# A change to a kernel

A Trainium2 kernel in raw Bass for eight cores. Each change is traced through the code before it is run; then its result is given, and at the end why.

## The inputs

From the reference program:

~~~python
kernel_name = 'mk_adj_resnorm_d2_adj_r2_e01957'
_drawn_inputs = setup_inputs
def setup_inputs(seed: int=0):
    np.random.seed(seed)
    _w = jnp.asarray
    def _rec_inputs():
        import jax
        import jax.numpy as jnp
        _gk = jax.random.key(seed)
        x = -0.0002928 + 1 * jax.random.normal(jax.random.fold_in(_gk, 1), (2048, 512), jnp.float32)
        _a = jax.random.bernoulli(jax.random.fold_in(_gk, 2), 0.000976562, (2048, 2048))
        _a = jnp.logical_or(_a, jnp.swapaxes(_a, -1, -2))
        _a = jnp.logical_or(_a, jnp.eye(2048, dtype=bool))
        _af = _a.astype(jnp.float32)
        adj = _af
        return (x, adj)
    x, adj = _rec_inputs()
    def _L0_gnn_setup():
        import jax, jax.numpy as jnp
        import numpy as np
        N = 2048
        D_IN = 512
        H = 16
        DH = D_IN // H
        ALPHA = 0.2
        MASK_VAL = -65500.0
        key = jax.random.key(seed)
        ks = jax.random.split(key, 7)
        x = jax.random.normal(ks[0], (N, D_IN), dtype=jnp.float32)
        adj = jax.random.randint(ks[1], (N, N), 0, 2).astype(jnp.float32)
        s = 1.0 / np.sqrt(D_IN)
        W_seq = jax.random.normal(ks[2], (D_IN, D_IN), dtype=jnp.float32) * s
        a1 = jax.random.normal(ks[3], (DH,), dtype=jnp.float32) / np.sqrt(DH)
        a2 = jax.random.normal(ks[4], (DH,), dtype=jnp.float32) / np.sqrt(DH)
        W_out = jax.random.normal(ks[5], (D_IN, D_IN), dtype=jnp.float32) * s
        b_out = jax.random.normal(ks[6], (D_IN,), dtype=jnp.float32) * 0.01
        return {'x': x, 'adj': adj, 'W_seq': W_seq, 'a1': a1, 'a2': a2, 'W_out': W_out, 'b_out': b_out}
    _L0_gnn_all = _L0_gnn_setup()
    _L0_gnn_in = {k: v for k, v in _L0_gnn_all.items() if k in ('W_seq', 'a1', 'a2', 'W_out', 'b_out')}
    del _L0_gnn_all
    def _L1_gnn_setup():
        import jax, jax.numpy as jnp
        import numpy as np
        N = 4096
        IN_FEATURES = 512
        OUT_FEATURES = 512
        key = jax.random.key(seed)
        k_x, k_adj, k_w, k_b = jax.random.split(key, 4)
        x = jax.random.normal(k_x, (N, IN_FEATURES), dtype=jnp.float32)
        adj = jax.random.uniform(k_adj, (N, N), dtype=jnp.float32)
        stdv = 1.0 / np.sqrt(OUT_FEATURES)
        weight = jax.random.uniform(k_w, (IN_FEATURES, OUT_FEATURES), dtype=jnp.float32, minval=-stdv, maxval=stdv)
        bias = jax.random.uniform(k_b, (OUT_FEATURES,), dtype=jnp.float32, minval=-stdv, maxval=stdv)
        return {'x': x, 'adj': adj, 'weight': weight, 'bias': bias}
    _L1_gnn_all = _L1_gnn_setup()
    _L1_gnn_in = {k: v for k, v in _L1_gnn_all.items() if k in ('weight', 'bias')}
    del _L1_gnn_all
    return {'x': x, 'adj': adj, 'L0_gnn_W_seq': _L0_gnn_in['W_seq'], 'L0_gnn_a1': _L0_gnn_in['a1'], 'L0_gnn_a2': _L0_gnn_in['a2'], 'L0_gnn_W_out': _L0_gnn_in['W_out'], 'L0_gnn_b_out': _L0_gnn_in['b_out'], 'L1_gnn_weight': _L1_gnn_in['weight'], 'L1_gnn_bias': _L1_gnn_in['bias']}
def setup_inputs(seed=0):
    import zlib
    import numpy as np
    out = dict(_drawn_inputs(seed))
    spreads = {}
    factors = {'L0_gnn_b_out': 3.896, 'L1_gnn_bias': 3.878}
    for name, (base, spread) in spreads.items():
        noise = np.random.default_rng([zlib.crc32(name.encode()), seed]).standard_normal(out[name].shape)
        drawn = base * np.exp(spread * noise) if base else spread * noise
        out[name] = jnp.asarray(drawn.astype(out[name].dtype))
    for name, factor in factors.items():
        out[name] = (out[name] * factor).astype(out[name].dtype)
    return out
~~~

## The kernel

This version passes the check below. Parts that the changes do not touch are left out, as marked.

~~~python
import numpy as np
import concourse.bass as bass
from concourse import mybir
from contextlib import ExitStack
P = 128
N = 2048
D = 512
H = 16
DH = D // H
T = N // P
KC = D // P
CORES = 8
OWN = N // CORES
OT = OWN // P
# ... lines 15 to 17 left out
RT = NR // P
# ... lines 19 to 28 left out
LONG = RT
SETS = RT + 1
BUFFERS = 4
ROW = N + K
ORDER = [0, 1, LONG] + list(range(2, RT))
FIRST_MIXED = 3
SUMS = 3
# ... lines 36 to 48 left out
HALVED = (0, 1, 2)
ROWS = 5
LONG_ROW = RT % ROWS
CB = BLOCK * P
# ... lines 53 to 62 left out
STEEP = 2.0 ** 40
UP = 64.0
# ... lines 65 to 70 left out
PARTS = ((0, 0), (0, 1), (1, 0))
fp32, fp16 = mybir.dt.float32, mybir.dt.float16
# ... lines 73 to 76 left out
def spread(ap, shape):
    return ap.to_broadcast(shape)
# ... lines 79 to 81 left out
    def sb(self, name, shape, dt):
        return self.ctx.enter_context(self.nc.sbuf_tensor(name, shape, dt))
    def pb(self, name, shape, dt):
        return self.ctx.enter_context(self.nc.psum_tensor(name, shape, dt))
    def sem(self, name):
        if (self.stage, name) not in self.sems:
            taken = self.again.pop() if self.again else self.nc.alloc_semaphore(f"{self.stage}_{name}")
            self.sems[self.stage, name] = taken
        return self.sems[self.stage, name]
# ... lines 91 to 97 left out
        self.idb = r.sb("idb", [P, P], fp16)
        self.w16 = [[r.sb(f"w_{m}{w}", [P, KC, D], fp16) for w in ("h", "l")] for m in ("out", "gcn")]
        self.bias = r.sb("bias", [P, 2, D], fp32)
        self.x1 = r.sb("x1_own", [P, OT, D], fp32)
# ... lines 102 to 116 left out
        self.before = r.sb("before", [P, P], fp16)
# ... lines 118 to 128 left out
        self.xr = self.aux[:, :, 0:D]
# ... lines 130 to 133 left out
        self.aux_listed_in = r.sem("aux_listed_in")
# ... lines 135 to 150 left out
def prepare(nc, kept, lists, io):
    with ExitStack() as ctx:
        r = Room(nc, ctx, "prepare", io)
        sb, pb, sem = r.sb, r.pb, r.sem
        sc = kept.sc
        xs, rows, idx = lists.xs, lists.rows, lists.idx
        xp = [sb(f"x{w}", [P, KC, 2, CB], fp16) for w in ("h", "l")]
# ... lines 158 to 188 left out
        before = lists.before
# ... lines 190 to 253 left out
        x_split = sem("x_split")
# ... lines 255 to 292 left out
        def _(sp):
# ... lines 294 to 323 left out
        def _(pool):
# ... lines 325 to 403 left out
        def _(act):
# ... lines 405 to 425 left out
            def count(t):
# ... lines 427 to 483 left out
        def _(dve):
            def x_low(b, parts=(0, 1)):
                halves = np.split(np.arange(CB), 2 if b in HALVED else 1)
# ... lines 487 to 598 left out
            nc.vector.scalar_tensor_tensor(wp16[1][:, :, D:WX], wa[:], UP, wp16[0][:, :, D:WX], ALU.mult,
                                           ALU.subtract).then_inc(wa_split, 1)
# ... lines 601 to 634 left out
            nc.vector.tensor_tensor(behind[:], lists.own_place[:], own_list[:, :, K], ALU.subtract).then_inc(list_step, 1)
# ... lines 636 to 638 left out
            nc.vector.tensor_tensor(chosen[:], spread(lists.one_to_eight[:][:, None, :], [P, 2 * CHUNKS[0], K]),
                                    spread(behind[:][:, :, None], [P, 2 * CHUNKS[0], K]), ALU.is_equal).then_inc(list_step, 1)
# ... lines 641 to 662 left out
        def _(pe):
            def x_tile(x, k, t):
                return xp[x][:, k, t // BLOCK % 2, t % BLOCK * P:(t % BLOCK + 1) * P]
            def project(t):
                b = t // BLOCK
                pe.wait_ge(x_split, splits(b) + 1 if b in HALVED and t % BLOCK < BLOCK // 2 else splits(b + 1))
# ... lines 669 to 763 left out
def attend_lists(nc, kept, lists, io):
    with ExitStack() as ctx:
        r = Room(nc, ctx, "lists", io)
        sb, pb, sem = r.sb, r.pb, r.sem
        nodes, idx = lists.nodes, lists.idx
        wh, wl = kept.w16[0]
# ... lines 770 to 779 left out
        top_s = sb("top_s", [P, SETS, H], fp32)
        scores16 = sb("scores16", [P, 2, SETS, 2, H], fp16)
# ... lines 782 to 786 left out
        rec = sb("rec", [P, 2, 2, H], fp32)
        ht = sb("ht", [P, 2, D], fp32)
        hp = sb("hp", [P, 2, 2, D], fp16)
        h_t = sb("h_t", [P, 2, 2, KC, P], fp16)
        y = sb("y", [P, 2, D], fp32)
# ... lines 792 to 797 stand in the diff
        rs = sb("rs", [P, 2, 1], fp32)
        shift = sb("shift", [P, 2, 1], fp32)
        consts = sb("consts", [P, 3], fp32)
        smax = sb("smax", [P, 2 * H], fp32)
        gmx = sb("gmx", [2 * H, 1], fp32)
        grow = sb("grow", [1, 2 * H], fp32)
        x1r = sb("x1r", [P, 2, D], fp32)
        xp = sb("xp", [P, 2, 2, D], fp16)
# ... lines 806 to 809 left out
        pacc = [pb(f"pacc{u}", [P, D], fp32) for u in range(SUMS)]
        scores_bank = pb("scores_bank", [P, BANK], fp32)
        ph = pb("ph", [P, 2, KC, P], fp16)
        pm = pb("pm", [P, D], fp32)
        pg = [pb(f"pg{u}", [P, 2, OWN], fp32) for u in range(2)]
        pden = pm[:, 0:RT * H].rearrange("p (t h) -> p t h", t=RT)
        longer_at = pm[:, RT * H:RT * H + 1]
        pmax = pm[:, RT * H + P:RT * H + 2 * P]
        expanded = scores_bank[:, 0:W * 2 * H].rearrange("p (c a h) -> p c a h", a=2, h=H)
        den = scores_bank[:, W * 2 * H:(W * 2 + SETS) * H].rearrange("p (s h) -> p s h", h=H)
        lists_out = pg[0][:].rearrange("p a n -> p (a n)")[:, 0:2 * W * COLUMNS].rearrange("p (c n) -> p c n", n=COLUMNS)
        long_sums = pacc[ORDER.index(LONG)][:, BANK // 2:BANK // 2 + 2]
        long_list = pacc[ORDER.index(LONG)][:, 0:CHUNKS[LONG] * COLUMNS].rearrange("p (c n) -> p c n", n=COLUMNS)
        turning = [ph[:].rearrange("p w k n -> p (w k) n"),
# ... lines 824 to 865 left out
        h_ready = sem("h_ready")
        h_high = sem("h_high")
        h_split = sem("h_split")
        h_turned = sem("h_turned")
        h_out = sem("h_out")
        mixed = sem("mixed")
        y_ready = sem("y_ready")
        y_neg = sem("y_neg")
        y_exp = sem("y_exp")
        y_elu = sem("y_elu")
        z_ready = sem("z_ready")
        stats_ready = sem("stats_ready")
        var_ready = sem("var_ready")
        consts_set = sem("consts_set")
# ... lines 880 to 885 stand in the diff
        sums_high = sem("sums_high")
        bias_loaded = sem("bias_loaded")
        sums_low = sem("sums_low")
        own_biased = sem("own_biased")
        own_mixed = sem("own_mixed")
# ... lines 891 to 897 left out
        SLOTS = range(SETS + 4)
# ... lines 899 to 901 left out
        own_out = pacc[0:OT]
        def edges_of(n):
            return CHUNKS[ORDER[n]]
# ... lines 905 to 910 left out
        def mixed_in(n):
            if n == FIRST_MIXED:
                return [t for t in range(RT) if ORDER.index(t) < n]
            return [t for t in range(RT) if ORDER.index(t) == n - 1 >= FIRST_MIXED]
        def mixed_later(n):
            return FIRST_MIXED <= n < HELPED[0]
        def bank(n):
# ... lines 918 to 923 stand in the diff
            sp.dma_start(lists.aux[:, 0:OT, :], io["aux"][0:OWN, :].rearrange("(t p) n -> p t n", p=P)
                         ).then_inc(lists.aux_own_in, 16)
            sp.dma_start(kept.bias[:].rearrange("p m n -> p (m n)"), io["biases"]).then_inc(bias_loaded, 16)
            for t in range(OT):
                sp.wait_ge(own_ready, t + 1)
                sp.dma_start(io["out"][t * P:(t + 1) * P, :], y_own[:, t]).then_inc(written, 16)
        @block.gpsimd
        def _(pool):
            def fetch(n):
                for k in range(edges_of(n)):
                    nc.gpsimd.indirect_dma_start(
                        nodes[:, n % BUFFERS, k, :], None, io["table"],
                        bass.IndirectOffsetOnAxis(ap=lists.edges[:, BASE[ORDER[n]] + k:BASE[ORDER[n]] + k + 1], axis=0)
# ... lines 937 to 942 left out
            def rstd(t):
                u = t % 2
                pool.wait_ge(var_ready, t + 1)
                if t >= 2:
                    pool.wait_ge(x1_ready, 2 * (t - 1))
                nc.gpsimd.tensor_tensor(ve[:, u], mv[:, u, 1:2], consts[:, 0:1], ALU.add).then_inc(rstd_step, 1)
                nc.gpsimd.tensor_tensor(neg[:, u], mv[:, u, 0:1], consts[:, 2:3], ALU.mult).then_inc(rstd_step, 1)
                pool.wait_ge(rstd_step, 3 * t + 1)
                nc.gpsimd.tensor_tensor(rs[:, u], ve[:, u], consts[:, 1:2], ALU.pow).then_inc(rstd_step, 1)
                pool.wait_ge(rstd_step, 3 * t + 3)
                nc.gpsimd.tensor_tensor(shift[:, u], neg[:, u], rs[:, u], ALU.mult).then_inc(rstd_ready, 1)
# ... lines 954 to 966 left out
            for n in range(SETS + RSTD_AT + 1):
                if n < SETS:
# ... lines 969 to 973 left out
                    elif ORDER[n] >= OT:
                        pool.wait_ge(listed_chunks, (1, 3, 4)[(ORDER[n] - OT) // 2])
                    fetch(n)
                for t in mixed_in(n - RSTD_AT):
# ... lines 978 to 980 left out
                if n == SETS + 2:
                    pool.wait_ge(x_split, OT)
                    for t in range(OT):
                        nc.gpsimd.tensor_tensor(kept.x1[:, t], kept.x1[:, t], kept.bias[:, 1, :], ALU.add).then_inc(own_biased, 1)
# ... lines 985 to 990 left out
        def _(act):
            def edge_exp(n):
# ... lines 993 to 995 left out
                nc.scalar.activation(el[:, n % 2, 0:edges_of(n)], es[:, n % 2, 0:edges_of(n)], ACT.Exp).then_inc(e_exp, 1)
            def keep_rows(s):
                j, c = TURNS.index(s), CHUNKS[s]
                act.wait_ge(rows_turned, j + 1)
                nc.scalar.activation(edge_rows[:, BASE[s]:BASE[s] + c, :], turning[j % 2][:, 0:c, :], ACT.Copy).then_inc(rows_ready, 1)
            def x1_high(t):
                u = t % 2
# ... lines 1003 to 1031 stand in the diff
            keep_rows(3)
            edge_exp(0)
            keep_rows(LONG)
            for n in SLOTS:
                if n - 1 == ORDER.index(LONG):
                    act.wait_ge(set_summed, n)
                    nc.scalar.activation(part[:, 0], bank(n - 1)[:], ACT.Copy).then_inc(part_high, 1)
                if mixed_later(n - 1):
                    for t in mixed_in(n - 1)[:-1]:
                        elu_exp(t)
                    for t in mixed_in(n):
                        high(t)
                    edge_exp(n + 1)
                    for t in mixed_in(n - 2):
                        x1_high(t)
# ... lines 1047 to 1052 stand in the diff
                    for t in mixed_in(n - 1):
                        elu_exp(t)
                for t in mixed_in(n):
                    high(t)
                if n < SETS:
                    for t in mixed_in(n - 1):
                        elu_exp(t)
                for t in early[:1]:
                    turned(t)
                if n + 1 < SETS:
# ... lines 1063 to 1068 left out
                if n == 1:
                    act.wait_ge(lists.aux_own_in, 16)
                    act.wait_ge(lists.aux_listed_in, 16 * (RT - OT))
                    act.wait_ge(long_masked, 1)
                    nc.scalar.activation(lists.from_own, lists.al, ACT.Copy).then_inc(al_high, 1)
                for t in mixed_in(n - 2):
                    x1_high(t)
                for t in late:
                    turned(t)
            for u in range(2):
# ... lines 1079 to 1082 left out
                nc.scalar.activation(kept.g16[0][:, 2 * u:2 * u + 2], pg[u][:], ACT.Copy).then_inc(sums_high, 1)
        @block.vector
        def _(dve):
            def guards(first, end):
# ... lines 1087 to 1092 left out
                nc.vector.tensor_tensor(top_s[:, first:end], lists.row_scores[:, first:end, 0],
                                        spread(kept.G[:, None, H:2 * H], shape), ALU.add).then_inc(guard_step, 1)
# ... lines 1095 to 1100 left out
                nc.vector.tensor_tensor(kept16[1], at, kept16[0], ALU.subtract).then_inc(guard_step, 1)
# ... lines 1102 to 1109 left out
            def list_chunks(j, first, count, found):
                at = 5 * j
                dve.wait_ge(list_out, j + 1)
                nc.vector.tensor_tensor(behind[:, 0:count], lists.place[:, 0:count], found[:, 0:count, K],
                                        ALU.subtract).then_inc(list_step, 1)
# ... lines 1115 to 1118 left out
                nc.vector.tensor_tensor(chosen[:, 0:count], spread(lists.one_to_eight[:][:, None, :], [P, count, K]),
                                        spread(behind[:, 0:count][:, :, None], [P, count, K]), ALU.is_equal).then_inc(list_step, 1)
                dve.wait_ge(list_step, at + 3)
                nc.vector.tensor_tensor(chosen[:, 0:count], chosen[:, 0:count], found[:, 0:count, 0:K], ALU.mult).then_inc(list_step, 1)
                dve.wait_ge(list_step, at + 4)
                nc.vector.tensor_reduce(column[:, 0:count], chosen[:, 0:count], AX.X, ALU.add).then_inc(list_step, 1)
# ... lines 1125 to 1143 left out
            def edge_low(n):
                u, c = n % 2, edges_of(n)
                dve.wait_ge(e_leaky, n + 1)
                nc.vector.tensor_tensor(es[:, u, 0:c], es[:, u, 0:c], expanded[:, 0:c, 1], ALU.subtract).then_inc(e_low, 1)
            def weigh(n, k):
# ... lines 1149 to 1151 left out
                nc.vector.tensor_tensor(at, at, spread(el[:, n % 2, k, :][:, :, None], [P, H, DH]),
                                        ALU.mult).then_inc(weighed, 1)
            def den_sum(t):
                if t == 0:
                    dve.wait_ge(den_summed, 1)
                    nc.vector.tensor_tensor(long_den[:], pden, spread(lists.unlisted[:][:, :, None], [P, RT, H]),
                                            ALU.add).then_inc(den_out, 1)
                    dve.wait_ge(den_out, 1)
                dve.wait_ge(den_ready, ORDER.index(t) + 1)
                nc.vector.scalar_tensor_tensor(rec[:, t % 2, 0], den[:, t], TINY, long_den[:, t], ALU.max, ALU.add).then_inc(den_added, 1)
            def den_rec(t):
                dve.wait_ge(den_added, t + 1)
                nc.vector.reciprocal(rec[:, t % 2, 1], rec[:, t % 2, 0]).then_inc(rec_made, 1)
            def normalise(t):
# ... lines 1166 to 1186 stand in the diff
                if t < OT:
                    dve.wait_ge(lists.aux_own_in, 16)
                else:
                    dve.wait_ge(lists.aux_listed_in, 16 * (RT - OT))
                if t >= 2:
                    dve.wait_ge(x1_ready, 2 * (t - 1))
                nc.vector.scalar_tensor_tensor(z[:, u], ye[:, u], -1.0, lists.xr[:, t, :], ALU.add,
                                               ALU.add).then_inc(z_ready, 1)
            def stats(t):
                dve.wait_ge(z_ready, t + 1)
                nc.vector.bn_stats(st[:, t % 2], z[:, t % 2]).then_inc(stats_ready, 1)
            def variance(t):
                dve.wait_ge(stats_ready, t + 1)
                nc.vector.bn_aggr(mv[:, t % 2], st[:, t % 2]).then_inc(var_ready, 1)
            def x_last(t):
# ... lines 1202 to 1211 stand in the diff
                                               ALU.is_gt, ALU.mult).then_inc(long_masked, 1)
                dve.wait_ge(long_masked, 1)
                nc.vector.max_index(found2[:], lists.eight_ones[:], lists.rest_ended).then_inc(long_searched, 1)
                dve.wait_ge(long_searched, 1)
                nc.vector.tensor_scalar(valid[:], found2[:, 0:LONG_K], float(N), None, ALU.is_lt).then_inc(long_step, 1)
# ... lines 1217 to 1246 left out
            def part_low(n):
# ... lines 1248 to 1250 left out
                nc.vector.tensor_tensor(den16[:, 1], den[:, LONG], den16[:, 0], ALU.subtract).then_inc(part_split, 1)
                dve.wait_ge(part_high, 1)
                nc.vector.tensor_tensor(part[:, 1], bank(n)[:], part[:, 0], ALU.subtract).then_inc(part_split, 1)
# ... lines 1254 to 1256 left out
            def do(step, tiles):
                for t in tiles:
                    step(t)
# ... lines 1260 to 1272 left out
            for n in SLOTS:
                after, now, norm = mixed_in(n - 1), mixed_in(n), mixed_in(n - 2)
                if n < FIRST_MIXED:
                    if n == 1:
                        guards(OT, SETS)
                    for k in range(edges_of(n)):
                        weigh(n, k)
                    if n < 2:
                        for t in range(*BATCHES[n + 1]):
                            spread_rows(t)
# ... lines 1283 to 1288 stand in the diff
                    do(den_sum, now)
                    do(den_rec, now)
                    do(normalise, now)
                    do(elu, after)
                    do(h_low, now)
                    do(add_x, after)
                    do(stats, after)
                    do(variance, after)
                    do(x_last, norm)
                    do(x_low, norm)
                    continue
                if mixed_later(n - 1):
                    weigh_some(n, 0)
                    do(biased, after[:-1])
# ... lines 1303 to 1311 left out
                    do(elu, after[:-1])
                    do(h_low, now)
                    edge_low(n + 1)
                    do(biased, after[-1:])
# ... lines 1316 to 1352 left out
            for u in range(2):
                dve.wait_ge(sums_high, u + 1)
                nc.vector.tensor_tensor(kept.g16[1][:, 2 * u:2 * u + 2], pg[u][:], kept.g16[0][:, 2 * u:2 * u + 2],
                                        ALU.subtract).then_inc(sums_low, 1)
            dve.wait_ge(own_biased, OT)
            for t in range(OT):
# ... lines 1359 to 1362 left out
                nc.vector.bn_stats(st_own[:, t], z_own[:, t]).then_inc(own_stats, 1)
                dve.wait_ge(own_stats, t + 1)
                nc.vector.bn_aggr(mv_own[:, t], st_own[:, t]).then_inc(own_var, 1)
# ... lines 1366 to 1370 left out
        def _(pe):
            def sum_edges(n, ks):
                last = None
                for k in ks:
# ... lines 1375 to 1377 left out
                    else:
                        pe.wait_ge(last_weighed, HELP * HELPED.index(n) + k - by_dve(n) + 1)
                    if k == 0:
                        pe.wait_ge(rows_ready, TURNS.index(s) + 1)
                        if n >= SUMS:
                            if ORDER[n - SUMS] == LONG:
                                pe.wait_ge(part_split, 3)
                            else:
                                pe.wait_ge(h_ready, ORDER[n - SUMS] + 1)
# ... lines 1387 to 1399 left out
            def list_rows(first, end, out):
                pe.wait_ge(spread_made, TURNS.index(end - 1) - OT + 1)
# ... lines 1402 to 1412 left out
            def expand(n):
                s = ORDER[n]
# ... lines 1415 to 1418 left out
                if n > FIRST_MIXED:
                    pe.wait_ge(den_added, len([t for m in range(n) for t in mixed_in(m)]))
# ... lines 1421 to 1428 left out
            def sum_weights(n):
                s = ORDER[n]
                if n + 1 < SETS:
                    pe.wait_ge(e_low, n + 2)
                else:
                    pe.wait_ge(den_added, len([t for m in range(n + 1) for t in mixed_in(m)]))
                for k in range(CHUNKS[s]):
                    last = nc.tensor.matmul(den[:, s], edge_rows[:, BASE[s] + k, :], el[:, n % 2, k, :], start=(k == 0),
                                            stop=(k == CHUNKS[s] - 1))
                last.then_inc(den_ready, 1)
            def add_long(t):
                for w in range(2):
                    last = nc.tensor.matmul(bank(ORDER.index(t))[:], lists.long_row[:, t, :], part[:, w], start=False,
# ... lines 1442 to 1456 stand in the diff
                    pe.wait_ge(y_ready, t)
                for k in range(KC):
                    for m, (x, w) in enumerate(PARTS):
                        last = nc.tensor.matmul(pm[:], h_t[:, t % 2, x, k, :], (wh, wl)[w][:, k, :],
# ... lines 1461 to 1471 stand in the diff
                                                stop=(t == RT - 1 and w == 1), skip_group_check=True)
                    if t == RT - 1 and k == 1:
                        last.then_inc(first_sums, 1)
                last.then_inc(gathered, 1)
# ... lines 1476 to 1491 left out
            list_rows(LONG, SETS, long_list)
            turn_rows(LONG)
            for n in SLOTS:
                now = mixed_in(n)
                ks = range(edges_of(n)) if n < SETS else []
                begun = (1 if mixed_later(n - 1) else min(2, len(ks) - 1)) if ks else 0
                held = max(begun, len(ks) - 3) if ks else 0
                if n - 1 == ORDER.index(LONG):
# ... lines 1500 to 1509 left out
                sum_edges(n, ks[0:begun])
                if n + 1 < SETS:
                    expand(n + 1)
                if mixed_later(n - 1):
                    mix(mixed_in(n - 1)[-1])
                sum_edges(n, ks[begun:held])
                if n < SETS:
                    for t in mixed_in(n - 3):
# ... lines 1518 to 1520 left out
                if n >= SETS:
                    for t in mixed_in(n - 3):
                        gather(t)
                if n in HELPED:
                    sum_edges(n, ks[held:-1])
                    for t in now:
                        mix(t)
                    sum_edges(n, ks[-1:]).then_inc(set_summed, 1)
                    sum_weights(n)
                    add_long(ORDER[n])
                    continue
                if ks:
                    sum_edges(n, ks[held:]).then_inc(set_summed, 1)
                    if n < 2:
                        list_batch(n + 1)
                    sum_weights(n)
                    if n > ORDER.index(LONG):
# ... lines 1538 to 1544 stand in the diff
            def own_high(t, u):
                pe.wait_ge(sums_high, u + 1)
                for k in range(2 * u, 2 * u + 2):
                    for w in range(2):
                        nc.tensor.matmul(own_out[t][:], kept.g16[0][:, k, t * P:(t + 1) * P], kept.w16[1][w][:, k, :],
# ... lines 1550 to 1557 left out
            pe.wait_ge(h_ready, RT - 1)
# ... lines 1559 to 1575 left out
def clear(nc, sems):
    with nc.Block() as block:
        @block.sync
        def _(sp):
            for s in sems:
                sp.sem_clear(s)
def dense_values(nc, kept, ways, io):
    with ExitStack() as ctx:
        r = Room(nc, ctx, "dense_values", io)
        sb, pb, sem = r.sb, r.pb, r.sem
        V, S2, sc = ways.V, ways.S2, kept.sc
        xs = V[:].rearrange("p t h c -> p (t h c)")[:, 0:2 * KC * N].bitcast(fp32).rearrange("p (k n) -> p k n", k=KC)
        xp = [sb(f"dx{w}", [P, KC, N], fp16) for w in ("h", "l")]
# ... lines 1589 to 1604 left out
        x_split = sem("x_split")
# ... lines 1606 to 1613 left out
        def _(sp):
# ... lines 1615 to 1621 left out
        def _(act):
            act.wait_ge(exp_in, 1)
            nc.scalar.activation(F[:, 0], tt[:], ACT.Exp).then_inc(exp_out, 1)
            nc.scalar.activation(F[:, 1], tt[:], ACT.Exp, scale=SLOPE).then_inc(exp_out, 1)
            act.wait_ge(w_loaded, 16)
            nc.scalar.activation(wp16[0][:], wf[:], ACT.Copy, scale=UP).then_inc(w_high, 1)
            for k in range(KC):
                act.wait_ge(x_loaded[k], 16)
                nc.scalar.activation(xp[0][:, k], xs[:, k], ACT.Copy).then_inc(x_high, 1)
            for t in range(T):
                act.wait_ge(scaled, 2 * t + 2)
                nc.scalar.activation(V[:, t, :, 0:CV], vt[:, t % 2].rearrange("p h a c -> p h (a c)"),
                                     ACT.Copy).then_inc(v_high, 1)
        @block.vector
        def _(dve):
# ... lines 1637 to 1639 left out
            nc.vector.tensor_tensor(tt[:], sc[:, :, 1, :], spread(kept.G[:, None, H:2 * H], [P, T, H]),
                                    ALU.subtract).then_inc(exp_in, 1)
# ... lines 1642 to 1644 left out
            nc.vector.scalar_tensor_tensor(wp16[1][:], wf[:], UP, wp16[0][:], ALU.mult, ALU.subtract).then_inc(w_split, 1)
            for k in range(KC):
                dve.wait_ge(x_high, k + 1)
                nc.vector.tensor_tensor(xp[1][:, k], xs[:, k], xp[0][:, k], ALU.subtract).then_inc(x_split, 1)
            dve.wait_ge(exp_out, 2)
            for t in range(T + 1):
                u = t % 2
                if t < T:
# ... lines 1653 to 1655 left out
                    nc.vector.tensor_tensor(vt[:, u, :, :, 0:DH],
                                            spread(psq[u][:].rearrange("p (h d) -> p h d", h=H)[:, :, None, :],
                                                   [P, H, 2, DH]),
                                            spread(F[:, :, t, :].rearrange("p a h -> p h a")[:, :, :, None],
                                                   [P, H, 2, DH]), ALU.mult).then_inc(scaled, 1)
                    nc.vector.tensor_scalar(vt[:, u, :, :, DH], F[:, :, t, :].rearrange("p a h -> p h a"), UP, None,
                                            ALU.mult).then_inc(scaled, 1)
                if t:
                    dve.wait_ge(v_high, t)
                    nc.vector.tensor_tensor(V[:, t - 1, :, CV:CW], vt[:, 1 - u].rearrange("p h a c -> p h (a c)"),
                                            V[:, t - 1, :, 0:CV], ALU.subtract).then_inc(v_split, 1)
        @block.tensor
        def _(pe):
# ... lines 1669 to 1673 left out
            pe.wait_ge(x_split, KC)
# ... lines 1675 to 1682 left out
def dense_rows(nc, kept, ways, io, half):
    with ExitStack() as ctx:
        r = Room(nc, ctx, "dense_rows", io)
        sb, pb, sem = r.sb, r.pb, r.sem
# ... lines 1687 to 1704 left out
        def _(sp):
# ... lines 1706 to 1717 left out
        def _(pool):
# ... lines 1719 to 1726 left out
        def _(act):
            act.wait_ge(row_step, 4)
            nc.scalar.activation(ea[:], ea[:], ACT.Exp).then_inc(row_exp, 1)
            for t in range(RT):
                for f in range(2):
                    act.wait_ge(edges_turned, 2 * t + f + 1)
                    nc.scalar.activation(adjT[:, t, f * (T // 2):(f + 1) * (T // 2), :], pat[f][:], ACT.Copy,
                                         scale=float(FP8_ONE)).then_inc(edges_out, 1)
        @block.vector
        def _(dve):
            nc.vector.tensor_tensor(t1[:], kept.sc[:, half * RT:(half + 1) * RT, 0, :],
                                    spread(kept.G[:, None, H:2 * H], [P, RT, H]), ALU.add).then_inc(row_step, 1)
# ... lines 1739 to 1741 left out
            nc.vector.tensor_tensor(ea[:, :, 0], t1[:], lr[:], ALU.subtract).then_inc(row_step, 1)
            nc.vector.scalar_tensor_tensor(ea[:, :, 1], t1[:], SLOPE, lr[:], ALU.mult, ALU.subtract).then_inc(row_step, 1)
# ... lines 1744 to 1747 left out
        def _(pe):
# ... lines 1749 to 1757 left out
def dense_way(nc, kept, io):
    sems, halves = io["sems"], ("dense_rows", "dense_attend", "dense_finish")
# ... lines 1760 to 1771 left out
def dense_attend(nc, ways, io, half):
    with ExitStack() as ctx:
        r = Room(nc, ctx, "dense_attend", io)
        sb, pb, sem = r.sb, r.pb, r.sem
# ... lines 1776 to 1810 left out
        def _(sp):
# ... lines 1812 to 1816 left out
        def _(act):
# ... lines 1818 to 1826 left out
            for h in range(H):
# ... lines 1828 to 1831 left out
                for c in range(NCH):
                    for j in range(CH * c + CH // 2, CH * (c + 1)):
                        ins = nc.scalar.activation(edge[a][:, j, :].bitcast(fp8), s1b[a][:], ACT.Sigmoid,
                                                   bias=S2[:, h, 1, j:j + 1], scale=STEEP, saturate=False)
# ... lines 1836 to 1840 left out
        def _(dve):
# ... lines 1842 to 1879 left out
        def _(pe):
# ... lines 1881 to 1889 left out
            for h in range(H):
# ... lines 1891 to 1895 left out
                for c in range(NCH):
                    pe.wait_ge(masked, NCH * h + c + 1)
                    for j in range(CH * c, CH * (c + 1)):
                        for i in range(RT):
                            b, o = i // TB, (i % TB) * CW
                            ins = nc.tensor.matmul(pe_e[a][:, b, o:o + CW],
                                                   edge[a][:, j, i * P:(i + 1) * P].bitcast(fp8), V[:, j, h, :],
                                                   start=(j == 0 and i % TB == 0), stop=(j == T - 1),
                                                   skip_group_check=True)
                ins.then_inc(head_done, 1)
        @block.gpsimd
        def _(pool):
# ... lines 1908 to 1924 left out
def dense_finish(nc, kept, ways, io, half):
    with ExitStack() as ctx:
        r = Room(nc, ctx, "dense_finish", io)
        sb, pb, sem = r.sb, r.pb, r.sem
        hid, al, idb = ways.hid, ways.al, kept.idb
        wh, wl = kept.w16[0]
        tag = f"_{half}"
        xr = sb(f"xr{tag}", [P, RT, D], fp32)
        rec = sb(f"rec{tag}", [P, RT, H], fp32)
        ht = sb(f"ht{tag}", [P, 2, D], fp32)
        hp = sb(f"hp{tag}", [P, 2, 2, D], fp16)
        h_t = sb(f"h_t{tag}", [P, 2, 2, KC, P], fp16)
        y = sb(f"y{tag}", [P, 2, D], fp32)
        ye = sb(f"ye{tag}", [P, 2, D], fp32)
        z = sb(f"z{tag}", [P, 2, D], fp32)
        st = sb(f"st{tag}", [P, 2, 6], fp32)
        mv = sb(f"mv{tag}", [P, 2, 2], fp32)
        ve = sb(f"ve{tag}", [P, 2, 1], fp32)
        rs = sb(f"rs{tag}", [P, 2, 1], fp32)
        consts = sb(f"consts{tag}", [P, 2], fp32)
        x1r = sb(f"x1r{tag}", [P, 2, D], fp32)
        xp = sb(f"xp{tag}", [P, 2, 2, D], fp16)
        ph = [pb(f"ph{u}{tag}", [P, 2, KC, P], fp16) for u in range(2)]
        pm = [pb(f"pm{u}{tag}", [P, D], fp32) for u in range(2)]
# ... lines 1949 to 1957 left out
        def x1(t):
            return kept.x1[:, t, :] if t < first else x1r[:, t % 2, :]
        block = ctx.enter_context(nc.Block())
        @block.sync
        def _(sp):
# ... lines 1963 to 1965 left out
        def _(pool):
# ... lines 1967 to 1989 left out
        def _(act):
# ... lines 1991 to 2027 left out
        def _(dve):
# ... lines 2029 to 2031 left out
            def biased(t):
# ... lines 2033 to 2048 left out
            def norm(t):
# ... lines 2050 to 2053 left out
            def x_low(t):
# ... lines 2055 to 2074 left out
        def _(pe):
# ... lines 2076 to 2083 left out
            def mix(t):
                pe.wait_ge(h_out, t + 1)
                if t >= 2:
                    pe.wait_ge(y_ready, t - 1)
                for k in range(KC):
                    for m, (x, w) in enumerate(PARTS):
                        last = nc.tensor.matmul(pm[t % 2][:], h_t[:, t % 2, x, k, :], (wh, wl)[w][:, k, :],
                                                start=(k == 0 and m == 0), stop=(k == KC - 1 and m == 2))
                last.then_inc(mixed, 1)
# ... lines 2093 to 2105 left out
def write_own(nc, kept, io):
    with ExitStack() as ctx:
        r = Room(nc, ctx, "write", io)
        sb, pb, sem = r.sb, r.pb, r.sem
        wh, wl = kept.w16[1]
# ... lines 2111 to 2114 left out
        mv = sb("mv_own", [P, OT, 2], fp32)
        ve = sb("ve_own", [P, OT, 1], fp32)
        rs = sb("rs_own", [P, OT, 1], fp32)
# ... lines 2118 to 2125 left out
        def _(sp):
# ... lines 2127 to 2131 left out
        def _(pool):
# ... lines 2133 to 2143 left out
        def _(dve):
# ... lines 2145 to 2157 left out
        def _(pe):
# ... lines 2159 to 2164 left out
def result_landed(nc, io):
    with nc.Block() as block:
        @block.sync
        def _(sp):
# ... lines 2169 to 2179 left out
        kept = Kept(nc, ctx, io)
# ... lines 2181 to 2211 left out
~~~

## The check

Each version is built for the chip and then run in the instruction-level simulator with its race detector on. The run must end, and the outputs must be finite and agree with the reference within bounds. A version can fail by a data race, a semaphore race, a deadlock, NaN or inf, wrong values, a read of memory that it has not written, or a refusal by the build. The simulator fills memory that was never written with NaN and refuses most reads of bytes that still belong to an earlier tile. The race detector takes semaphore waits and drains, with what follows from them, as order. Queue order serves between TensorE's matmuls and transposes, except in the row-tile case below; on another engine it does not order a compute instruction's write after an earlier compute instruction's read, whatever the distance. It also counts as data races, when nothing orders them, two engines on one PSUM bank and 32-partition quadrant, reads included; two matmuls from different row tiles of one tiling mode into one bank and quadrant; and two Pool instructions in which different Q7 cores both read or both write the same 16 partitions, the cores being counted from each operand's start partition. A wait on an engine's compute instruction covers its earlier compute instructions. Most reads of SBUF or PSUM bytes last written under another tensor's name are refused, padding included.

## Change 1, to the kernel above

~~~diff
--- before.py
+++ after.py
@@ -792,6 +792,7 @@
         ye = sb("ye", [P, 2, D], fp32)
         z = sb("z", [P, 2, D], fp32)
         st = sb("st", [P, 2, 6], fp32)
+        last_st = sb("last_st", [P, 2, 6], fp32)
         mv = sb("mv", [P, 2, 2], fp32)
         ve = sb("ve", [P, 2, 1], fp32)
         neg = sb("neg", [P, 2, 1], fp32)
@@ -880,6 +881,7 @@
         rstd_step = sem("rstd_step")
         rstd_ready = sem("rstd_ready")
         x1_ready = sem("x1_ready")
+        last_x1 = sem("last_x1")
         x_split = sem("x_split")
         gathered = sem("gathered")
         first_sums = sem("first_sums")
@@ -918,6 +920,11 @@
             return pacc[n % SUMS]
         def x1(t):
             return kept.x1[:, t, :] if t < OT else x1r[:, t % 2, :]
+        def halves(t):
+            if t < RT - 1:
+                return [(t + 1, slice(0, D), slice(0, H), slice(0, KC))]
+            return [(RT + p, slice(p * D // 2, (p + 1) * D // 2), slice(p * H // 2, (p + 1) * H // 2),
+                     slice(p * KC // 2, (p + 1) * KC // 2)) for p in range(2)]
         block = ctx.enter_context(nc.Block())
         @block.sync
         def _(sp):
@@ -1003,29 +1010,33 @@
                 act.wait_ge(rstd_ready, t + 1)
                 if t >= 2:
                     act.wait_ge(gathered, t - 1)
-                nc.scalar.activation(xp[:, u, 0], z[:, u], ACT.Identity, bias=shift[:, u], scale=rs[:, u]).then_inc(x1_ready, 1)
+                for _, d, _, _ in halves(t):
+                    nc.scalar.activation(xp[:, u, 0, d], z[:, u, d], ACT.Identity, bias=shift[:, u], scale=rs[:, u]).then_inc(x1_ready, 1)
                 if t < RT - 1:
                     nc.scalar.activation(x1(t), z[:, u], ACT.Identity, bias=shift[:, u], scale=rs[:, u]).then_inc(x1_ready, 1)
             def high(t):
                 u = t % 2
-                act.wait_ge(h_ready, t + 1)
                 if t >= 2:
                     act.wait_ge(h_turned, t - 1)
-                nc.scalar.activation(hp[:, u, 0], ht[:, u], ACT.Copy).then_inc(h_high, 1)
+                for count, d, _, _ in halves(t):
+                    act.wait_ge(h_ready, count)
+                    nc.scalar.activation(hp[:, u, 0, d], ht[:, u, d], ACT.Copy).then_inc(h_high, 1)
             def elu_exp(t):
                 u = t % 2
-                act.wait_ge(y_ready, t + 1)
                 if t >= 2:
                     act.wait_ge(z_ready, t - 1)
-                nc.scalar.activation(ye[:, u], y[:, u], ACT.Relu, scale=-1.0).then_inc(y_neg, 1)
-                act.wait_ge(y_neg, t + 1)
-                nc.scalar.activation(ye[:, u], ye[:, u], ACT.Exp, scale=-1.0).then_inc(y_exp, 1)
+                for count, d, _, _ in halves(t):
+                    act.wait_ge(y_ready, count)
+                    nc.scalar.activation(ye[:, u, d], y[:, u, d], ACT.Relu, scale=-1.0).then_inc(y_neg, 1)
+                    act.wait_ge(y_neg, count)
+                    nc.scalar.activation(ye[:, u, d], ye[:, u, d], ACT.Exp, scale=-1.0).then_inc(y_exp, 1)
             def turned(t):
-                act.wait_ge(h_turned, t + 1)
                 if t >= 2:
                     act.wait_ge(mixed, t - 1)
-                nc.scalar.activation(h_t[:, t % 2].rearrange("p w k n -> p (w k n)"),
-                                     ph[:].rearrange("p w k n -> p (w k n)"), ACT.Copy).then_inc(h_out, 1)
+                for count, _, _, ks in halves(t):
+                    act.wait_ge(h_turned, count)
+                    nc.scalar.activation(h_t[:, t % 2, :, ks].rearrange("p w k n -> p w (k n)"),
+                                         ph[:, :, ks].rearrange("p w k n -> p w (k n)"), ACT.Copy).then_inc(h_out, 1)
             keep_rows(0)
             keep_rows(1)
             keep_rows(2)
@@ -1047,6 +1058,12 @@
                     elu_exp(mixed_in(n - 1)[-1])
                     for t in mixed_in(n):
                         turned(t)
+                    continue
+                if n > SETS:
+                    for t in mixed_in(n - 2):
+                        x1_high(t)
+                    for t in mixed_in(n - 1):
+                        elu_exp(t)
                     continue
                 early, late = ([], mixed_in(n)) if LATE_WEIGHTS < n < HELPED[0] else (mixed_in(n), [])
                 if n >= SETS:
@@ -1166,21 +1183,40 @@
                 u = t % 2
                 dve.wait_ge(rec_made, t + 1)
                 dve.wait_ge(summed, t + 1)
-                nc.vector.tensor_tensor(ht[:, u].rearrange("p (h d) -> p h d", h=H),
-                                        bank(ORDER.index(t))[:].rearrange("p (h d) -> p h d", h=H),
-                                        spread(rec[:, u, 1, :][:, :, None], [P, H, DH]), ALU.mult).then_inc(h_ready, 1)
+                for _, d, hs, _ in halves(t):
+                    heads = hs.stop - hs.start
+                    nc.vector.tensor_tensor(ht[:, u, d].rearrange("p (h d) -> p h d", h=heads),
+                                            bank(ORDER.index(t))[:, d].rearrange("p (h d) -> p h d", h=heads),
+                                            spread(rec[:, u, 1, hs][:, :, None], [P, heads, DH]), ALU.mult).then_inc(h_ready, 1)
             def h_low(t):
-                dve.wait_ge(h_high, t + 1)
-                nc.vector.tensor_tensor(hp[:, t % 2, 1], ht[:, t % 2], hp[:, t % 2, 0], ALU.subtract).then_inc(h_split, 1)
+                for count, d, _, _ in halves(t):
+                    dve.wait_ge(h_high, count)
+                    nc.vector.tensor_tensor(hp[:, t % 2, 1, d], ht[:, t % 2, d], hp[:, t % 2, 0, d],
+                                            ALU.subtract).then_inc(h_split, 1)
             def biased(t):
-                dve.wait_ge(mixed, t + 1)
                 dve.wait_ge(bias_loaded, 16)
-                nc.vector.scalar_tensor_tensor(y[:, t % 2], pm[:], 1.0 / UP, kept.bias[:, 0, :], ALU.mult,
-                                               ALU.add).then_inc(y_ready, 1)
+                for count, d, _, _ in halves(t):
+                    dve.wait_ge(mixed, count)
+                    nc.vector.scalar_tensor_tensor(y[:, t % 2, d], pm[:, d], 1.0 / UP, kept.bias[:, 0, d], ALU.mult,
+                                                   ALU.add).then_inc(y_ready, 1)
             def elu(t):
                 u = t % 2
                 dve.wait_ge(y_exp, t + 1)
                 nc.vector.scalar_tensor_tensor(ye[:, u], y[:, u], 0.0, ye[:, u], ALU.max, ALU.add).then_inc(y_elu, 1)
+            def finish_last(t):
+                u = t % 2
+                dve.wait_ge(lists.aux_listed_in, 16 * (RT - OT))
+                dve.wait_ge(x1_ready, 2 * (t - 1))
+                for p, (count, d, _, _) in enumerate(halves(t)):
+                    dve.wait_ge(y_exp, count)
+                    nc.vector.scalar_tensor_tensor(ye[:, u, d], y[:, u, d], 0.0, ye[:, u, d], ALU.max, ALU.add).then_inc(y_elu, 1)
+                    dve.wait_ge(y_elu, count)
+                    nc.vector.scalar_tensor_tensor(z[:, u, d], ye[:, u, d], -1.0, lists.xr[:, t, d], ALU.add,
+                                                   ALU.add).then_inc(z_ready, 1)
+                    dve.wait_ge(z_ready, count)
+                    nc.vector.bn_stats(last_st[:, p], z[:, u, d]).then_inc(stats_ready, 1)
+                dve.wait_ge(stats_ready, RT + 1)
+                nc.vector.bn_aggr(mv[:, u], last_st[:].rearrange("p a s -> p (a s)")).then_inc(var_ready, 1)
             def add_x(t):
                 u = t % 2
                 dve.wait_ge(y_elu, t + 1)
@@ -1202,10 +1238,13 @@
                 if t == RT - 1:
                     dve.wait_ge(rstd_ready, t + 1)
                     nc.vector.tensor_scalar(x1(t), z[:, t % 2], mv[:, t % 2, 0:1], rs[:, t % 2], ALU.subtract,
-                                            ALU.mult).then_inc(x1_ready, 1)
+                                            ALU.mult).then_inc(last_x1, 1)
             def x_low(t):
-                dve.wait_ge(x1_ready, 2 * t + 2)
-                nc.vector.tensor_tensor(xp[:, t % 2, 1], x1(t), xp[:, t % 2, 0], ALU.subtract).then_inc(x_split, 1)
+                if t == RT - 1:
+                    dve.wait_ge(last_x1, 1)
+                for p, (_, d, _, _) in enumerate(halves(t)):
+                    dve.wait_ge(x1_ready, 2 * t + 1 + p if t == RT - 1 else 2 * t + 2)
+                    nc.vector.tensor_tensor(xp[:, t % 2, 1, d], x1(t)[:, d], xp[:, t % 2, 0, d], ALU.subtract).then_inc(x_split, 1)
             def find_long():
                 dve.wait_ge(lists.long_edges_in, 16)
                 nc.vector.scalar_tensor_tensor(lists.rest, lists.node, lists.long_last[:], lists.rows[LONG_ROW],
@@ -1283,6 +1322,12 @@
                     weights_of(n + 1)
                     if n < 2:
                         list_batch(n + 1)
+                    continue
+                if n > SETS:
+                    do(x_last, norm)
+                    do(x_low, norm)
+                    do(biased, after)
+                    do(finish_last, after)
                     continue
                 if n >= SETS:
                     do(biased, after)
@@ -1442,15 +1487,30 @@
                                             stop=(w == 1))
                 last.then_inc(summed, 1)
             def h_turn(t):
-                pe.wait_ge(h_split, t + 1)
                 if t >= 1:
                     pe.wait_ge(h_out, t)
                 else:
                     pe.wait_ge(rows_ready, len(TURNS))
-                for w in range(2):
-                    for k in range(KC):
-                        last = nc.tensor.transpose(ph[:, w, k, :], hp[:, t % 2, w, k * P:(k + 1) * P], kept.idb[:])
-                last.then_inc(h_turned, 1)
+                for count, _, _, ks in halves(t):
+                    pe.wait_ge(h_split, count)
+                    for w in range(2):
+                        for k in range(ks.start, ks.stop):
+                            last = nc.tensor.transpose(ph[:, w, k, :], hp[:, t % 2, w, k * P:(k + 1) * P], kept.idb[:])
+                    last.then_inc(h_turned, 1)
+            def mix_last(t):
+                pe.wait_ge(y_ready, t)
+                pe.wait_ge(h_out, RT)
+                for k in range(0, KC // 2):
+                    for m, (x, w) in enumerate(PARTS):
+                        nc.tensor.matmul(pm[:], h_t[:, t % 2, x, k, :], (wh, wl)[w][:, k, :], start=(k == 0 and m == 0),
+                                         stop=False, skip_group_check=True)
+                pe.wait_ge(h_out, RT + 1)
+                for _, d, _, _ in halves(t):
+                    for k in range(KC // 2, KC):
+                        for m, (x, w) in enumerate(PARTS):
+                            last = nc.tensor.matmul(pm[:, d], h_t[:, t % 2, x, k, :], (wh, wl)[w][:, k, d], start=False,
+                                                    stop=(k == KC - 1 and m == 2), skip_group_check=True)
+                    last.then_inc(mixed, 1)
             def mix(t):
                 pe.wait_ge(h_out, t + 1)
                 if t >= 1:
@@ -1461,11 +1521,14 @@
                                                 start=(k == 0 and m == 0), stop=(k == KC - 1 and m == 2))
                 last.then_inc(mixed, 1)
             def gather(t):
-                pe.wait_ge(x_split, t + 1)
                 pe.wait_ge(al_high, 1)
                 pe.wait_ge(listed_chunks, 4)
                 pe.wait_ge(rows_ready, len(TURNS))
                 for k in range(KC):
+                    if k == 0:
+                        pe.wait_ge(x_split, t + 1)
+                    elif k == KC // 2 and t == RT - 1:
+                        pe.wait_ge(x_split, RT + 1)
                     for w in range(2):
                         last = nc.tensor.matmul(pg[k // 2][:, k % 2], xp[:, t % 2, w, k * P:(k + 1) * P],
                                                 lists.from_own[:, t, :], start=(t == 0 and w == 0 and k % 2 == 0),
@@ -1538,7 +1601,10 @@
                         add_long(ORDER[n])
                 if not mixed_later(n):
                     for t in now:
-                        mix(t)
+                        if t == RT - 1:
+                            mix_last(t)
+                        else:
+                            mix(t)
                 for t in now[1:]:
                     mix(t - 1)
                     h_turn(t)
~~~

### Trace

1. The hunks, in order.
 - `last_st` [P,2,6] fp32 is a new SBUF tensor, 48 bytes per partition.
 - `last_x1` is a new semaphore.
 - `halves(t)` gives one piece with count t+1 for t < RT-1, and two pieces with counts RT and RT+1 for t = RT-1.
 - ACT: `x1_high`, `high`, `elu_exp` and `turned` loop over the pieces (`xp`, `hp`, `ye`, `h_t`, PSUM `ph`).
 - ACT slots n > SETS get their own branch.
 - DVE: `normalise`, `h_low` and `biased` loop over the pieces (PSUM `pacc`, `pm`). `finish_last` is new, `x_last` moves to `last_x1`, and `x_low` goes by halves.
 - DVE slots n > SETS get their own branch.
 - PE: `h_turn` goes by halves into `ph`, `mix_last` writes `pm` by column halves, and `gather` splits its `x_split` wait.
 - PE calls `mix_last` for t = RT-1.

2. Constants. `kept.sc[:, half * RT:(half + 1) * RT, 0, :]` with T = 16 tiles and two halves gives RT = 8. Then LONG = 8, SETS = 9, ORDER = [0,1,8,2,3,4,5,6,7]. OT = 2, KC = 4, D = 512.
 `mixed_in(3)` = [0,1], `mixed_in(4)` = [2], ..., `mixed_in(8)` = [6], `mixed_in(9)` = [7], and `mixed_in(10)` onwards is empty.
 So tile 7 is projected in slot 9, activated in slot 10, normalised in slot 11 and gathered in slot 12. `halves(7)` gives counts 8 and 9, columns 0:256 and 256:512, heads 0:8 and 8:16, and ks 0:2 and 2:4.

3. Do the counts still meet? Tiles 0 to 6 give one increment each to `h_ready`, `h_high`, `h_split`, `h_turned`, `h_out`, `mixed`, `y_ready`, `y_neg`, `y_exp`, `y_elu`, `z_ready`, `stats_ready` and `x_split`. Tile 7 adds two, reaching 8 and 9, as its waits ask.
 `x1_ready` gains 2 per tile for tiles 0 to 6, which is 14; `x1_high(7)` takes it to 15 and 16. `x_low(7)` waits `2 * t + 1 + p` = 15, 16.
 The former DVE increment now goes to `last_x1`, so only ACT raises `x1_ready`. Counts agree.

4. Can the reordered slots deadlock? Slot 10 on ACT: `x1_high(6)` waits `rstd_ready` 7 and `gathered` 5. `variance(6)` sits in DVE slot 9, and `gather(4)` runs in PE slot 9 before `mix_last(7)`. `elu_exp(7)` then waits `y_ready` 8.
 Slot 10 on DVE: `x_low(6)` waits `x1_ready` 14 from the first ACT item, then `biased(7)` waits `mixed` 8. `mix_last(7)` waits `y_ready` 7 from DVE slot 9, and `h_out` 8 and 9 from ACT slot 9.
 Slot 11: `x1_high(7)` waits `gathered` 6, from `gather(5)` in PE slot 10, which waits `x_split` 6 from DVE slot 9. `gather(7)` in PE slot 12 waits 8, then at k = 2 waits 9. No cycle appears. The place where `h_turn(7)` is called in slot 9 is in left-out lines, but it must precede `mix_last(7)`, which needs `h_out`.

5. `normalise(7)` reads bank 8 % 3 = 2, `pacc[2]`, in two pieces on DVE, after `summed` 8. ACT reads only `ht`, in SBUF. PE's `own_out` is `pacc[0:2]`, other banks. Nothing there conflicts.

6. `h_turn(7)` and `turned(7)`: does PE write `ph` while ACT reads it? The tensor is `ph = pb("ph", [P, 2, KC, P], fp16)`, 2·4·128·2 = 2048 bytes per partition, exactly one bank. The other tensors are three `pacc`, `scores_bank`, `pm` and two `pg`, so all eight banks are taken and `ph` is one of them.
 First trip on PE: `pe.wait_ge(h_split, count)` with 8, four transposes into ph[:, 0:2, 0:2], then `h_turned` 8. Second trip: wait `h_split` 9, four transposes into ph[:, 0:2, 2:4], then `h_turned` 9.
 On ACT, `act.wait_ge(h_turned, count)` with 8 releases a read of `ph[:, :, ks]`, ks 0:2. Does anything order that read against PE's second four? PE's second wait is `h_split` 9, raised by the second `h_low` piece, which needs `h_high` 9, from the second `high(7)` piece. ACT issues that piece before `turned(7)`. So the chain orders PE only after ACT's `high`, not after the `h_out` 8 read. The only `h_out` wait in `h_turn` is `pe.wait_ge(h_out, t)`, that is 7, before both pieces. In the other direction ACT's first read waits for 8, not 9.
 The read and the second four transposes are therefore unordered, on the same bank and all four quadrants. Disjoint columns do not help: the Trainium skill, on PSUM, states that two engines collide on one bank and quadrant even at disjoint columns, and that colliding reads return wrong data. The check's detector counts this pair as a data race, reads included. The lines that could have closed the question do not.

7. `mix_last(7)` and `biased(7)`: the same question for `pm`. It is [P, 512] fp32, one bank. PE finishes columns 0:256, raises `mixed` to 8, and goes straight on to six matmuls into `pm[:, 256:512]` with no wait between. DVE, on `mixed` 8, reads `pm[:, 0:256]`. No DVE increment reaches PE before those matmuls: `y_ready` is awaited only as 7, at the top. A second unordered pair on one bank, PE write against DVE read.
 The accumulation itself is sound: the k = 0 matmul starts over the whole width, and later ones add.

8. `gather` at k = 2: pieces p = 0 and 1 of `xp[:, 1]` are covered by `x_split` 8 and 9. `pg[0]` is released by `first_sums` at k = 1 for t = 7 and the later matmuls go to `pg[1]`, a different bank. Clean.

9. `finish_last(7)`: `last_st[:, 0]` and `[:, 1]` are each written by `bn_stats` over 256 columns before `bn_aggr`, which waits `stats_ready` 9. The halves have equal counts, and 12 values make two groups, so the aggregate is that of 512. Writing z[:, 1] waits `x1_ready` 12, after `x1_high(5)` has read it; `mv[:, 1]` was read by `rstd(5)`, which precedes that too. `x_last(7)` waits `rstd_ready` 8 and the read of its result waits `last_x1` 1. Operands are SBUF and legal.

10. Weighing: counts, slot order, statistics and operand rules hold. Two bank sharings lack an order for tile 7. The earlier is `ph`, PE's second transposes against ACT's first copy; then `pm`, PE's second half against DVE's `biased`. Neither pair has an order on any schedule, so a detector that goes by order should report them without needing exact overlap. The forecast is a data race, a PSUM bank conflict, met first on `ph` in slot 9.

Verdict before the run: it fails with a data race (chance of passing: 4 in 100).

### Result

The version failed with a data race.

~~~text
PsumBankConflict: PSUM bank conflict (core 0): Activation READ(ph) and the earlier PE WRITE(ph) both use PSUM bank 4, partitions 0-31, and nothing orders them: the earlier instruction is PE instruction #1026 and engine Activation is only synchronized with PE instructions through #1022.
Prior Instruction I-2657 :  PE Matmult out=[dt.float16@ph_set+896:[[1024, 128], [1, 128]]] in=[dt.float16@idb_set:[[128, 128], [1, 128]], dt.float16@hp_set+1920:[[2048, 128], [1, 128]]] start_tensor_calc=True stop_tensor_calc=True is_transpose=True tile_size=(128, 128) tile_position=(0, 0)  update:S[lists_h_turned]++1
Current Instruction I-1446 : ACT Activation out=[dt.float16@h_t_set+1024:[[2048, 128], [512, 2], [1, 256]]] in=[dt.float16@ph_set:[[1024, 128], [512, 2], [1, 256]], 0, 1, 0] func=ActivationFunctionType.Copy  update:S[lists_h_out]++1
~~~

## Trying a fix

Step 6 found it. PE #1026 is the last second-half transpose, `ph` +896 with w = 1, k = 3; Activation, the `turned(7)` copy of ks 0:2, is synchronized only through #1022, the first half's end. Step 7's `pm` pair needs the same cure.

~~~diff
--- before.py
+++ after.py
@@ -1494,4 +1494,6 @@
                 for count, _, _, ks in halves(t):
                     pe.wait_ge(h_split, count)
+                    if count > RT:
+                        pe.wait_ge(h_out, count - 1)
                     for w in range(2):
                         for k in range(ks.start, ks.stop):
@@ -1506,5 +1508,6 @@
                                          stop=False, skip_group_check=True)
                 pe.wait_ge(h_out, RT + 1)
-                for _, d, _, _ in halves(t):
+                for count, d, _, _ in halves(t):
+                    pe.wait_ge(y_ready, count - 1)
                     for k in range(KC // 2, KC):
                         for m, (x, w) in enumerate(PARTS):
~~~

PE now starts the second transposes after `h_out` 8 and the second `pm` half after `y_ready` 8, so each follows the first half's read. `turned(7)` needs only `h_turned` 8 for that; `biased(7)` needs `mixed` 8 and, through `x_low(6)`, `gather(4)`, which PE issues earlier. No cycle shows and no total changes. Left-out lines around slot 9, or a race hidden so far, remain the risk, a modest one. Chance of passing: 86 in 100.

The patched version passed the check.

The pass confirms that no reported race is left and that no deadlock arose in the left-out slots; it was not run on a chip. The patch cures both pairs with waits and gives up two overlaps, one per bank. No run tested the `y_ready` hunk alone. The forecast's "`turned(7)` needs only `h_turned` 8" is false: `act.wait_ge(mixed, t - 1)` also asks for `mixed` 6, from tile 5's earlier mix.

## Why change 1 failed

The rule that decides the case is in both the message and the Trainium skill's PSUM page: two engines on one bank and quadrant need an order between them. The page adds that they collide even at disjoint columns. Before the change, one `h_turned` increment followed all eight transposes, and one `mixed` increment followed all of a tile's matmuls, so each reader started after the last write. On a chip an overlap would raise the collision error and could give ACT wrong data, by the skill page.

The trace in hindsight. Step 6 decided the case, and what it says of the missing `h_out` 8 wait holds. Recounted, the eight banks (three `pacc`, `scores_bank`, `ph`, `pm`, two `pg`), RT = 8 and the pieces' counts 8 and 9 hold.

Step 7's pair on `pm` also follows from the code, but the message does not name it, and no run had it as its only fault. The patched version orders both pairs.

Step 4 rests partly on left-out lines, among them the call of `h_turn(7)`. The failed run does not settle step 4's freedom from deadlock, nor steps 8 and 9. The patched version keeps the slot order, `gather` and `finish_last` unchanged and adds two waits on PE; its pass agrees with those steps.

To carry over. When one hand-over of a PSUM tile between TensorE and another engine is split into column pieces with a count each, check whether the producer's next piece can write the same bank and 32-partition quadrant while the first is read. Disjoint columns do not separate them, so either the pieces lie in different banks or quadrants, or the read and the next write need an order, such as a wait on the reader.
